# A change to a kernel

A Trainium2 kernel in raw Bass. Each change is traced through the code before it is run; then its result is given, and at the end why.

## The inputs

From the reference program:

~~~python
kernel_name = 'mk_vit_tower_d1_tok_img256_r4_06f017'
~~~

The reference program's inputs, by name, type and shape:

~~~text
x: float32 [32, 3, 64, 64]
L0_tok_W: float32 [64, 768]
L0_tok_b: float32 [64]
L0_attn_ln_g: float32 [64]
L0_attn_ln_b: float32 [64]
L0_attn_w_qkv: float32 [64, 768]
L0_attn_w_out: float32 [256, 64]
L0_attn_b_out: float32 [64]
L0_attn_res_kernel: float32 [8, 1, 33, 1]
L0_ffn_Wg: float32 [64, 8]
L0_ffn_bg: float32 [8]
L0_ffn_W1: float32 [8, 64, 128]
L0_ffn_b1: float32 [8, 128]
L0_ffn_W2: float32 [8, 128, 64]
L0_ffn_b2: float32 [8, 64]
~~~

## The kernel

This version passes the check below. Parts that the changes do not touch are left out, as marked.

~~~python
from contextlib import ExitStack
import numpy as np
import concourse.bass as bass
from concourse import mybir
F32 = mybir.dt.float32
BF16 = mybir.dt.bfloat16
F16 = mybir.dt.float16
ALU = mybir.AluOpType
ACT = mybir.ActivationFunctionType
AX = mybir.AxisListType.X
IMAGES = 32
TOKENS = 16
PADS = 112
ROWS = TOKENS + 1
PER_TILE = 7
TILES = -(-IMAGES // PER_TILE)
D = 64
HEADS = 8
DH = 32
CHUNKS = 6
EXPERTS = 8
HIDDEN = 128
ITERS = 6
EPS = 1e-5
BLOCKS = [min(PER_TILE, IMAGES - PER_TILE * t) for t in range(TILES)]
R = [ROWS * n for n in BLOCKS]
OFF = [ROWS * PER_TILE * t for t in range(TILES)]
RMAX = R[0]
ALL_ROWS = ROWS * IMAGES
C = HEADS * ROWS
WIDE = 128
ALPHA = 3.5
FAR = float(2.0 ** 100)
P128 = dict(tokw=CHUNKS * D, wvT=2 * D, woutbd=2 * 4 * D, w2=EXPERTS * D)
P65 = dict(wqk=2 * HEADS * DH, ln=2, wg=EXPERTS, w1=EXPERTS * HIDDEN)
P119 = dict(tokb=D, bout=D, toep=C)
CST = dict(ident=128, blocks=RMAX, wcol=ROWS, wsym=ROWS, eye=ROWS, selw=PER_TILE, winv=ROWS,
           before=EXPERTS * EXPERTS, farl=RMAX, farr=RMAX)
def starts(widths):
    out, at = {}, 0
    for name, w in widths.items():
        out[name] = (at, at + w)
        at += w
    return out, at
def vit_layer(nc, x_in, p128_in, p65_in, p119_in, b2_in, cst_in, out):
    with ExitStack() as ctx:
        def sb(name, shape, dt=F32):
            return ctx.enter_context(nc.sbuf_tensor(name, shape, dt))
        def sem(name):
            return ctx.enter_context(nc.semaphore(name))
        x_sb = sb("x_sb", [128, CHUNKS * ALL_ROWS])
        col128, n128 = starts(P128)
        col65, n65 = starts(P65)
        col119, n119 = starts(P119)
        colc, nc_ = starts(CST)
        p128 = sb("p128", [128, n128])
        p65 = sb("p65", [128, n65])
        p119 = sb("p119", [RMAX, n119])
        b2 = sb("b2", [128, D])
        cst = sb("cst", [128, nc_])
        def v128(name):
            return p128[:, col128[name][0]:col128[name][1]]
        def v65(name, rows=D):
            return p65[0:rows, col65[name][0]:col65[name][1]]
        def v119(name):
            return p119[:, col119[name][0]:col119[name][1]]
        def const(name, rows=128):
            return cst[0:rows, colc[name][0]:colc[name][1]]
        tokw = v128("tokw").rearrange("p (c e) -> p c e", c=CHUNKS)
        wvT = v128("wvT").rearrange("p (c e) -> p c e", c=2)
        woutbd = v128("woutbd").rearrange("p (c n) -> p c n", c=2)
        w2 = v128("w2").rearrange("p (e d) -> p e d", e=EXPERTS)
        wqk = v65("wqk", 128).rearrange("p (c m) -> p c m", c=4)
        wg = v65("wg", 128)
        w1 = v65("w1", 128).rearrange("p (e h) -> p e h", e=EXPERTS)
        toep = v119("toep").rearrange("p (h c) -> p h c", h=HEADS)
        ident = const("ident")
        h = sb("h", [RMAX, TILES, D])
        base = sb("base", [RMAX, TILES, D])
        h2 = sb("h2", [RMAX, TILES, D])
        conv = sb("conv", [RMAX, TILES, D])
        att = sb("att", [RMAX, D])
        res = sb("res", [RMAX, TILES, D])
        stats = sb("stats", [RMAX, TILES, 6])
        moments = sb("moments", [RMAX, TILES, 2])
        powarg = sb("powarg", [RMAX, TILES, 2])
        rstd = sb("rstd", [RMAX, TILES, 2])
        exponent = sb("exponent", [RMAX, 2])
        zero = sb("zero", [RMAX, HEADS])
        warm = sb("warm", [RMAX, 2])
        xc = sb("xc", [RMAX, TILES, D])
        xnT = sb("xnT", [128, ALL_ROWS])
        qT = sb("qT", [128, 2, 2, RMAX])
        kT = sb("kT", [128, 2, 2, 4, RMAX])
        wvo = sb("wvo", [128, HEADS * D])
        v = sb("v", [RMAX, TILES, HEADS * D])
        score = sb("score", [RMAX, 2, HEADS, ROWS])
        smax = sb("smax", [RMAX, 2, HEADS])
        e = sb("e", [RMAX, 2, HEADS, ROWS])
        z = sb("z", [RMAX, 2, HEADS])
        rz = sb("rz", [RMAX, 2, HEADS])
        a = sb("a", [RMAX, TILES, HEADS, ROWS])
        peaks = sb("peaks", [RMAX, 2, TILES])
        colw = sb("colw", [PER_TILE, TILES, HEADS, ROWS])
        peak = sb("peak", [RMAX, 2])
        peak2 = sb("peak2", [2, 1])
        peakd = sb("peakd", [2, 2])
        scale = sb("scale", [RMAX, 1])
        rscale = sb("rscale", [RMAX, 1])
        ones2 = sb("ones2", [2, RMAX])
        bd = sb("bd", [RMAX, TILES, 2, HEADS, WIDE], F16)
        bd2 = sb("bd2", [RMAX, TILES, 2, HEADS, WIDE], F16)
        aT = sb("aT", [RMAX, TILES, 2, HEADS, WIDE], F16)
        a16 = sb("a16", [RMAX, TILES, 2, HEADS, ROWS], F16)
        x16 = sb("x16", [RMAX, TILES, 2, HEADS, ROWS], F16)
        x2_16 = sb("x2_16", [RMAX, TILES, 2, HEADS, ROWS], F16)
        w16 = sb("w16", [RMAX, TILES, 2, HEADS, ROWS], F16)
        blocks16 = sb("blocks16", [RMAX, RMAX], F16)
        ident16 = sb("ident16", [128, 128], F16)
        v3 = sb("v3", [RMAX, TILES, 3, HEADS * D], BF16)
        vrest = sb("vrest", [RMAX, 2, HEADS * D])
        toepbd = sb("toepbd", [RMAX, HEADS, RMAX])
        xm = sb("xm", [RMAX, TILES, HEADS, ROWS])
        xe = sb("xe", [RMAX, TILES, HEADS, ROWS])
        xw = sb("xw", [RMAX, TILES, HEADS, ROWS])
        yv3 = sb("yv3", [RMAX, 2, 3, HEADS * D], BF16)
        yvrest = sb("yvrest", [RMAX, 2, HEADS * D])
        farl = sb("farl", [128, RMAX], BF16)
        farr = sb("farr", [128, 4, RMAX], BF16)
        zn = sb("zn", [RMAX, TILES, D])
        zT = sb("zT", [128, TILES, RMAX])
        gate = sb("gate", [RMAX, EXPERTS])
        ahead = sb("ahead", [RMAX, 2, EXPERTS, EXPERTS])
        rank = sb("rank", [RMAX, EXPERTS])
        pick = sb("pick", [RMAX, TILES, EXPERTS])
        pickT = sb("pickT", [128, 2, RMAX])
        pickTb = sb("pickTb", [128, 2, RMAX], BF16)
        onehot = sb("onehot", [128, EXPERTS, HIDDEN], BF16)
        hid = sb("hid", [HIDDEN, 2, EXPERTS, RMAX])
        hidm = sb("hidm", [HIDDEN, 2, EXPERTS, RMAX])
        ps = ctx.enter_context(nc.psum_tensor("ps", [128, 8, 512], F32))
        def bank(b, rows, cols):
            return ps[0:rows, b, 0:cols]
        B_EMB, B_QK, B_V = 0, 1, 2
        B_COLS, AT_COLS = 0, D
        B_SCORE = 3
        B_XT, B_GRAM = 5, 5
        B_AT = 6
        B_WVO, B_PEAK, B_TOEP, B_IDLE = 3, 0, 1, 7
        def B_ITER(t): return 2 + t
        def B_YV(t): return t % 2
        def B_FFN(t): return t % 2
        B_ATT, B_MISC, B_UP, B_PICK = 2, 3, 4, 6
        x_in_sem = [sem(f"x_loaded{t}") for t in range(TILES)]
        tokw_loaded, wv_loaded, p65_loaded = sem("tokw_loaded"), sem("wv_loaded"), sem("p65_loaded")
        p119_loaded, cst_loaded, ffn_loaded = sem("p119_loaded"), sem("cst_loaded"), sem("ffn_loaded")
        bias_loaded, tokb_loaded = sem("bias_loaded"), sem("tokb_loaded")
        stored = sem("stored")
        wvo_done, emb_done, xt_done, qk_done, v_done = (sem(n) for n in (
            "wvo_done", "emb_done", "xt_done", "qk_done", "v_done"))
        score_done, cols_done, gram_done, at_done = (sem(n) for n in (
            "score_done", "cols_done", "gram_done", "at_done"))
        toep_done, peakT_done, peakb_done = sem("toep_done"), sem("peakT_done"), sem("peakb_done")
        x2_done, prod_done = sem("x2_done"), sem("prod_done")
        yv_done, att_done, zt_done, gate_done = (sem(n) for n in ("yv_done", "att_done", "zt_done", "gate_done"))
        up_done, pickT_done, pickb_done, ffn_done = (sem(n) for n in (
            "up_done", "pickT_done", "pickb_done", "ffn_done"))
        dve_step = sem("dve_step")
        conv_read, base_complete = sem("conv_read"), sem("base_complete")
        setup_done, choose_step = sem("setup_done"), sem("choose_step")
        emb_read, arg_ready, xc_ready = sem("emb_read"), sem("arg_ready"), sem("xc_ready")
        k_ready, score_ready, score_read = sem("k_ready"), sem("score_ready"), sem("score_read")
        a_ready, abd_ready = sem("a_ready"), sem("abd_ready")
        peak_ready, peakd_ready = sem("peak_ready"), sem("peakd_ready")
        ah_ready = sem("ah_ready")
        abd_act_ready = sem("abd_act_ready")
        al_ready = sem("al_ready")
        x_ready, xbd_ready, w_ready, x2l_ready, x2bd_ready = (sem(n) for n in (
            "x_ready", "xbd_ready", "w_ready", "x2l_ready", "x2bd_ready"))
        xh_ready, x2h_ready = sem("xh_ready"), sem("x2h_ready")
        xe_ready, wh_ready = sem("xe_ready"), sem("wh_ready")
        xl_ready, wl_ready = sem("xl_ready"), sem("wl_ready")
        x2bd_act_ready = sem("x2bd_act_ready")
        v_cut, v_cut_step = sem("v_cut"), sem("v_cut_step")
        yv1_ready, yvrest_ready, yv2_ready, yv3_ready = (sem(n) for n in (
            "yv1_ready", "yvrest_ready", "yv2_ready", "yv3_ready"))
        h2_read, arg2_ready, zn_ready = sem("h2_read"), sem("arg2_ready"), sem("zn_ready")
        gate_read, pick_ready, pickT_ready, hidm_ready, res_ready = (sem(n) for n in (
            "gate_read", "pick_ready", "pickT_ready", "hidm_ready", "res_ready"))
        wvo_ready, xnT_ready, qk_ready, v_ready, e_ready = (sem(n) for n in (
            "wvo_ready", "xnT_ready", "qk_ready", "v_ready", "e_ready"))
        cols_ready, gram_read, at_ready = sem("cols_ready"), sem("gram_read"), sem("at_ready")
        zT_ready, hid_ready = sem("zT_ready"), sem("hid_ready")
        xbd_act_ready = sem("xbd_act_ready")
        pool_setup, rstd_ready, rstd2_ready, base_ready, base_step = (sem(n) for n in (
            "pool_setup", "rstd_ready", "rstd2_ready", "base_ready", "base_step"))
        def x_tile(t, c):
            at = CHUNKS * OFF[t] + c * R[t]
            return x_sb[:, at:at + R[t]]
        def blocks(t, ap):
            return ap[:, :, None, :].broadcast_to([R[t], ap.shape[1], BLOCKS[t], ROWS])
        def mask(t, heads=HEADS):
            m = const("blocks", R[t])[:, 0:R[t]].rearrange("p (g c) -> p g c", c=ROWS)
            return m[:, None, :, :].broadcast_to([R[t], heads, BLOCKS[t], ROWS])
        def spread(engine_tt, dst, src, t, n):
            r = slice(0, R[t])
            shape = [R[t], 2 * HEADS, n, ROWS]
            m = blocks16[r, 0:n * ROWS].rearrange("p (g c) -> p g c", c=ROWS)
            return engine_tt(
                dst[r, t, :, :, 0:n * ROWS].rearrange("p s h (g c) -> p (s h) g c", c=ROWS),
                src[r, t].rearrange("p s h c -> p (s h) c")[:, :, None, :].broadcast_to(shape),
                m[:, None, :, :].broadcast_to(shape), ALU.mult)
        def by_image(ap):
            return ap.rearrange("p h (g c) -> p h g c", c=ROWS)
        ACT_BLOCKS = [2] * (TILES - 1) + [1]
        block = ctx.enter_context(nc.Block())
        fills = [("exponent", exponent[:], -0.5), ("xnT", xnT[:], 0.0), ("p65", p65[D:, :], 0.0),
                 ("wvo", wvo[D:, :], 0.0), ("kT", kT[:], 0.0),
                 ("peaks", peaks[:], 0.0), ("ones2", ones2[:], 1.0), ("zero", zero[:], 0.0),
                 ("b2", b2[:], 0.0), ("pickT", pickT[:], 0.0),
                 ("pickTb", pickTb[:], 0.0),
                 ("bd", bd[:, 0:TILES - 1, :, :, RMAX:], 0.0), ("bd", bd[:, TILES - 1, :, :, R[-1]:], 0.0),
                 ("aT", aT[:, 0:TILES - 1, :, :, RMAX:], 0.0), ("aT", aT[:, TILES - 1, :, :, R[-1]:], 0.0),
                 ("v", v[64:RMAX, TILES - 1, :], 0.0), ("base", base[64:RMAX, TILES - 1, :], 0.0),
                 ("bd2", bd2[:, 0:TILES - 1, :, :, RMAX:], 0.0), ("bd2", bd2[:, TILES - 1, :, :, R[-1]:], 0.0),
                 ("zT", zT[D:, :, :], 0.0), ("zT", zT[D:D + 1, :, :], 1.0)]
        def filled(name):
            return max(n + 1 for n, fill in enumerate(fills) if fill[0] == name)
        @block.sync
        def _(sp):
            sp.dma_start(p128[:, 0:CHUNKS * D], p128_in[:, 0:CHUNKS * D]).then_inc(tokw_loaded, 16)
            for t in range(TILES):
                cols = slice(CHUNKS * OFF[t], CHUNKS * (OFF[t] + R[t]))
                sp.dma_start(x_sb[:, cols], x_in[:, cols]).then_inc(x_in_sem[t], 16)
            sp.dma_start(p119[:, D:], p119_in[:, D:]).then_inc(p119_loaded, 16)
            sp.dma_start(p65[0:D, col65["w1"][0]:], p65_in[0:D, col65["w1"][0]:]).then_inc(ffn_loaded, 16)
            sp.dma_start(p128[:, col128["w2"][0]:], p128_in[:, col128["w2"][0]:]).then_inc(ffn_loaded, 16)
            sp.wait_ge(pool_setup, filled("p65"))
            bias_row = slice(col65["wg"][0], n65)
            sp.dma_start(p65[D:D + 1, bias_row], p65_in[D:D + 1, bias_row]).then_inc(bias_loaded, 16)
            sp.wait_ge(pool_setup, filled("b2"))
            sp.dma_start(b2[0:EXPERTS, :], b2_in).then_inc(bias_loaded, 16)
            for t in range(TILES):
                sp.wait_ge(res_ready, t + 1)
                sp.dma_start(out[OFF[t]:OFF[t] + R[t], :], res[0:R[t], t, :]).then_inc(stored, 16)
            sp.wait_ge(stored, 16 * TILES)
        @block.gpsimd
        def _(pool):
            def fill(n):
                if n:
                    pool.wait_ge(pool_setup, n)
                nc.gpsimd.memset(fills[n][1], fills[n][2]).then_inc(pool_setup, 1)
            def rstd_of(t):
                r = slice(0, R[t])
                pool.wait_ge(arg_ready, 2 * (t + 1))
                nc.gpsimd.tensor_tensor(rstd[r, t, :], powarg[r, t, :], exponent[r, :],
                                        ALU.pow).then_inc(rstd_ready, 1)
            first = filled("kT")
            for n in range(first):
                fill(n)
            def base_of(t):
                r = slice(0, R[t])
                if t == 0:
                    pool.wait_ge(p119_loaded, 16)
                pool.wait_ge(xc_ready, 2 * (t + 1))
                nc.gpsimd.tensor_tensor(base[r, t, :], h[r, t, :], v119("bout")[r, :],
                                        ALU.add).then_inc(base_step, 1)
                pool.wait_ge(base_step, t + 1)
                nc.gpsimd.tensor_tensor(base[r, t, :], base[r, t, :], h2[r, t, :],
                                        ALU.add).then_inc(base_ready, 1)
            def cut_v(t):
                r = slice(0, R[t])
                no_v = zero[r, 0:1].broadcast_to([R[t], HEADS * D])
                pool.wait_ge(v_ready, t + 1)
                nc.gpsimd.tensor_tensor(v3[r, t, 0], v[r, t], no_v, ALU.add).then_inc(v_cut_step, 1)
                pool.wait_ge(v_cut_step, 3 * t + 1)
                nc.gpsimd.tensor_tensor(vrest[r, t % 2], v[r, t], v3[r, t, 0], ALU.subtract).then_inc(v_cut_step, 1)
                pool.wait_ge(v_cut_step, 3 * t + 2)
                nc.gpsimd.tensor_tensor(v3[r, t, 1], vrest[r, t % 2], no_v, ALU.add).then_inc(v_cut_step, 1)
                pool.wait_ge(v_cut_step, 3 * t + 3)
                nc.gpsimd.tensor_tensor(v3[r, t, 2], vrest[r, t % 2], v3[r, t, 1], ALU.subtract).then_inc(v_cut, 1)
            pool.wait_ge(pool_setup, first)
            rstd_of(0)
            for s in range(TILES + 1):
                if s + 1 < TILES:
                    rstd_of(s + 1)
                if s == 0:
                    for n in range(first, len(fills)):
                        fill(n)
                    pool.wait_ge(pool_setup, len(fills))
                if s >= 1:
                    cut_v(s - 1)
            for t in range(TILES):
                base_of(t)
            def second_x(t, count):
                pool.wait_ge(xh_ready, count)
                nc.gpsimd.tensor_tensor(x16[0:R[t], t, 1], xm[0:R[t], t], x16[0:R[t], t, 0], ALU.subtract
                                        ).then_inc(xl_ready, 1)
            def less_eye(t):
                eye = const("eye", R[t])[:, None, :].broadcast_to([R[t], HEADS, ROWS])
                nc.gpsimd.tensor_tensor(xe[0:R[t], t], xm[0:R[t], t], eye, ALU.subtract).then_inc(xe_ready, 1)
            for t in range(TILES):
                second_x(t, t + 1)
                less_eye(t)
            with pool.Fori(0, ITERS) as it:
                for t in range(TILES):
                    pool.wait_ge(w_ready, it * TILES + (t + 1))
                    nc.gpsimd.tensor_tensor(w16[0:R[t], t, 0], xw[0:R[t], t],
                                            zero[0:R[t], :, None].broadcast_to([R[t], HEADS, ROWS]), ALU.add
                                            ).then_inc(wh_ready, 1)
                    pool.wait_ge(wh_ready, it * TILES + (t + 1))
                    nc.gpsimd.tensor_tensor(w16[0:R[t], t, 1], xw[0:R[t], t], w16[0:R[t], t, 0], ALU.subtract
                                            ).then_inc(wl_ready, 1)
                for t in range(TILES):
                    second_x(t, it * TILES + (TILES + t + 1))
                    less_eye(t)
            pool.wait_ge(conv_read, 1)
            pool.wait_ge(base_ready, TILES)
            nc.gpsimd.tensor_tensor(base[:, :, :], base[:, :, :], conv[:, :, :], ALU.add).then_inc(base_complete, 1)
            def third_yv(t):
                r, p = slice(0, R[t]), t % 2
                pool.wait_ge(yv2_ready, t + 1)
                nc.gpsimd.tensor_tensor(yv3[r, p, 2], yvrest[r, p], yv3[r, p, 1], ALU.subtract
                                        ).then_inc(yv3_ready, 1)
            third_yv(0)
            third_yv(1)
            for t in range(TILES):
                r = slice(0, R[t])
                pool.wait_ge(arg2_ready, t + 1)
                nc.gpsimd.tensor_tensor(rstd[r, t, 0:1], powarg[r, t, 0:1], exponent[r, 0:1],
                                        ALU.pow).then_inc(rstd2_ready, 1)
                if t + 2 < TILES:
                    third_yv(t + 2)
        @block.scalar
        def _(act):
            act.dma_start(p119[:, 0:D], p119_in[:, 0:D]).then_inc(tokb_loaded, 16)
            act.dma_start(cst[:, :], cst_in).then_inc(cst_loaded, 16)
            early = slice(0, col65["w1"][0])
            act.dma_start(p65[0:D, early], p65_in[0:D, early]).then_inc(p65_loaded, 16)
            wv = slice(col128["wvT"][0], col128["w2"][0])
            act.dma_start(p128[:, wv], p128_in[:, wv]).then_inc(wv_loaded, 16)
            ln = v65("ln")
            act.wait_ge(pool_setup, filled("exponent"))
            nc.scalar.activation(warm[:, :], exponent[:, :], ACT.Exp)
            def turned(t):
                if t == 0:
                    act.wait_ge(p65_loaded, 16)
                    act.wait_ge(pool_setup, filled("xnT"))
                act.wait_ge(xt_done, t + 1)
                cols = slice(OFF[t], OFF[t] + R[t])
                nc.scalar.activation(
                    xnT[0:D, cols].rearrange("p (n s) -> p n s", s=ROWS)[:, :, 1:ROWS],
                    bank(B_XT, D, R[t]).rearrange("p (n s) -> p n s", s=ROWS)[:, :, 1:ROWS],
                    ACT.Identity, bias=ln[:, 1:2], scale=ln[:, 0:1]).then_inc(xnT_ready, 1)
            def q_k_out(t):
                p = t % 2
                if t == 0:
                    act.wait_ge(pool_setup, filled("kT"))
                    act.wait_ge(wvo_done, 1)
                    nc.scalar.copy(wvo[0:D, :], bank(B_WVO, D, HEADS * D)).then_inc(wvo_ready, 1)
                act.wait_ge(qk_done, t + 1)
                if t >= 2:
                    act.wait_ge(score_done, 2 * (t - 1))
                nc.scalar.activation(qT[:, p, :, 0:R[t]],
                                     bank(B_QK, 128, 2 * R[t]).rearrange("p (c n) -> p c n", c=2),
                                     ACT.Copy, scale=DH ** -0.5).then_inc(qk_ready, 1)
                for j in range(4):
                    rows = slice(DH * j, DH * j + DH)
                    nc.scalar.copy(kT[rows, p, :, j, 0:R[t]],
                                   ps[rows, B_QK, 2 * R[t]:4 * R[t]].rearrange("p (c n) -> p c n", c=2)
                                   ).then_inc(qk_ready, 1)
            def v_out(t):
                r = slice(0, R[t])
                act.wait_ge(v_done, t + 1)
                nc.scalar.copy(v[r, t, :], bank(B_V, R[t], HEADS * D)).then_inc(v_ready, 1)
            def softmax_exp(t):
                act.wait_ge(score_ready, t + 1)
                nc.scalar.activation(e[0:R[t], t % 2], score[0:R[t], t % 2], ACT.Exp).then_inc(e_ready, 1)
            def first_a(t):
                act.wait_ge(a_ready, 2 * t + 1)
                nc.scalar.copy(a16[0:R[t], t, 0], a[0:R[t], t]).then_inc(ah_ready, 1)
            def spread_last(dst, src, t):
                r = slice(0, R[t])
                for g in range(BLOCKS[t] - ACT_BLOCKS[t], BLOCKS[t]):
                    last = nc.scalar.activation(
                        dst[r, t, :, :, ROWS * g:ROWS * g + ROWS].rearrange("p s h c -> p (s h) c"),
                        src[r, t].rearrange("p s h c -> p (s h) c"), ACT.Copy,
                        scale=const("blocks", R[t])[:, ROWS * g:ROWS * g + 1])
                return last
            def spread_a(t):
                if t == 0:
                    act.wait_ge(cst_loaded, 16)
                act.wait_ge(al_ready, t + 1)
                spread_last(bd, a16, t).then_inc(abd_act_ready, 1)
            def columns_out(t):
                act.wait_ge(cols_done, t + 1)
                nc.scalar.copy(colw[0:BLOCKS[t], t], ps[0:BLOCKS[t], B_COLS, AT_COLS:AT_COLS + C].rearrange(
                    "p (h c) -> p h c", c=ROWS)).then_inc(cols_ready, 1)
            def gram_out(t):
                act.wait_ge(gram_done, t + 1)
                nc.scalar.copy(xm[0:R[t], t], bank(B_GRAM, R[t], C).rearrange(
                    "p (h c) -> p h c", c=ROWS)).then_inc(gram_read, 1)
            def turned_a(t, part):
                if t == 0 and part == 0:
                    act.wait_ge(pool_setup, filled("aT"))
                act.wait_ge(at_done, 2 * t + part + 1)
                nc.scalar.copy(aT[0:R[t], t, part, :, 0:R[t]],
                               ps[0:R[t], B_AT + part, :].bitcast(F16).rearrange("p (h n) -> p h n", h=HEADS)[:, :, 0:R[t]]
                               ).then_inc(at_ready, 1)
            for s in range(TILES + 2):
                if s < TILES:
                    turned(s)
                if s >= 2:
                    spread_a(s - 2)
                if 1 <= s <= TILES:
                    softmax_exp(s - 1)
                if s >= 2:
                    columns_out(s - 2)
                    gram_out(s - 2)
                    turned_a(s - 2, 0)
                if s < TILES:
                    q_k_out(s)
                if 1 <= s <= TILES:
                    first_a(s - 1)
                if s >= 2:
                    turned_a(s - 2, 1)
                if s < TILES:
                    v_out(s)
            def first_x(t, count):
                act.wait_ge(x_ready, count)
                nc.scalar.copy(x16[0:R[t], t, 0], xm[0:R[t], t]).then_inc(xh_ready, 1)
            def spread_x(t, count):
                act.wait_ge(xl_ready, count)
                spread_last(bd, x16, t).then_inc(xbd_act_ready, 1)
            def first_x2(t, count):
                r = slice(0, R[t])
                act.wait_ge(w_ready, count)
                nc.scalar.activation(x2_16[r, t, 0], ps[r, B_ITER(t), 0:C].rearrange("p (h c) -> p h c", c=ROWS),
                                     ACT.Copy, scale=-1.0 / 7.0).then_inc(x2h_ready, 1)
            def spread_x2(t, count):
                act.wait_ge(x2l_ready, count)
                spread_last(bd2, x2_16, t).then_inc(x2bd_act_ready, 1)
            for t in range(TILES):
                first_x(t, t + 1)
                if t >= 1:
                    spread_x(t - 1, t)
            act.wait_ge(toep_done, 1)
            nc.scalar.copy(conv[:, :, :], bank(B_TOEP, RMAX, TILES * D).rearrange("p (t d) -> p t d", t=TILES)
                           ).then_inc(conv_read, 1)
            with act.Fori(0, ITERS) as it:
                for t in range(TILES):
                    first_x2(t, it * TILES + (t + 1))
                    if t == 0:
                        spread_x(TILES - 1, it * TILES + TILES)
                    else:
                        spread_x2(t - 1, it * TILES + t)
                for t in range(TILES):
                    first_x(t, it * TILES + (TILES + t + 1))
                    if t == 0:
                        spread_x2(TILES - 1, it * TILES + TILES)
                    else:
                        spread_x(t - 1, it * TILES + (TILES + t))
            def first_yv(t):
                act.wait_ge(yv_done, t + 1)
                if t >= 2:
                    act.wait_ge(att_done, t - 1)
                nc.scalar.activation(yv3[0:R[t], t % 2, 0], bank(B_YV(t), R[t], HEADS * D), ACT.Copy,
                                     scale=1.0 / ALPHA).then_inc(yv1_ready, 1)
            def second_yv(t):
                act.wait_ge(yvrest_ready, t + 1)
                nc.scalar.copy(yv3[0:R[t], t % 2, 1], yvrest[0:R[t], t % 2]).then_inc(yv2_ready, 1)
            def gelu(t, half):
                act.wait_ge(up_done, 2 * t + half + 1)
                if t >= 2 and half == 0:
                    act.wait_ge(hidm_ready, 2 * (t - 1))
                nc.scalar.activation(hid[:, t % 2, 4 * half:4 * half + 4, 0:R[t]],
                                     bank(B_UP + half, HIDDEN, 4 * R[t]).rearrange("p (e n) -> p e n", e=4),
                                     ACT.Gelu).then_inc(hid_ready, 1)
            def pick_out(t):
                p = t % 2
                act.wait_ge(pickT_done, t + 1)
                if t >= 2:
                    act.wait_ge(ffn_done, t - 1)
                src = bank(B_MISC, EXPERTS, R[t])
                nc.scalar.copy(pickTb[0:EXPERTS, p, 0:R[t]], src).then_inc(pickT_ready, 1)
                nc.scalar.copy(pickT[0:EXPERTS, p, 0:R[t]], src).then_inc(pickT_ready, 1)
            def z_out(t):
                act.wait_ge(zt_done, t + 1)
                nc.scalar.copy(zT[0:D, t, 0:R[t]], bank(B_MISC, D, R[t])).then_inc(zT_ready, 1)
            first_yv(0)
# ... lines 491 to 507 left out
        def _(dve):
            steps = [0]
            def own(instruction):
                steps[0] += 1
                instruction.then_inc(dve_step, 1)
                dve.wait_ge(dve_step, steps[0])
            tt, ts, stt = nc.vector.tensor_tensor, nc.vector.tensor_scalar, nc.vector.scalar_tensor_tensor
            def layernorm_stats(t, src):
                r = slice(0, R[t])
                own(nc.vector.bn_stats(stats[r, t, :], src))
                own(nc.vector.bn_aggr(moments[r, t, :], stats[r, t, :]))
            def masks():
                dve.wait_ge(cst_loaded, 16)
                nc.vector.tensor_copy(farl[:, :], const("farl")).then_inc(setup_done, 1)
                nc.vector.tensor_copy(farr[:, :, :], const("farr")[:, None, :].broadcast_to([128, 4, RMAX])
                                      ).then_inc(setup_done, 1)
                nc.vector.tensor_copy(blocks16[:, :], const("blocks", RMAX)).then_inc(setup_done, 1)
                nc.vector.tensor_copy(ident16[:, :], ident).then_inc(setup_done, 1)
            def other_constants():
                nc.vector.tensor_copy(onehot[:, :, :],
                                      ident[:, 0:EXPERTS][:, :, None].broadcast_to([128, EXPERTS, HIDDEN])).then_inc(setup_done, 1)
                dve.wait_ge(p119_loaded, 16)
                tt(by_image(toepbd[:, :, :]), blocks(0, toep), mask(0), ALU.mult).then_inc(setup_done, 1)
            def embed(t):
                r = slice(0, R[t])
                if t == 0:
                    dve.wait_ge(tokb_loaded, 16)
                dve.wait_ge(emb_done, t + 1)
                tt(h[r, t, :], bank(B_EMB, R[t], D), v119("tokb")[r, :], ALU.add).then_inc(emb_read, 1)
                dve.wait_ge(emb_read, t + 1)
                layernorm_stats(t, h[r, t, :])
                ts(powarg[r, t, 0:1], moments[r, t, 1:2], EPS, None, ALU.add).then_inc(arg_ready, 1)
                ts(powarg[r, t, 1:2], moments[r, t, 1:2], 1.0 + EPS, EPS * EPS, ALU.mult, ALU.add
                   ).then_inc(arg_ready, 1)
            def normalise(t):
                r = slice(0, R[t])
                dve.wait_ge(rstd_ready, t + 1)
                ts(xc[r, t, :], h[r, t, :], moments[r, t, 0:1], rstd[r, t, 1:2], ALU.subtract, ALU.mult
                   ).then_inc(xc_ready, 1)
                ts(h2[r, t, :], h[r, t, :], moments[r, t, 0:1], rstd[r, t, 0:1], ALU.subtract, ALU.mult
                   ).then_inc(xc_ready, 1)
# ... lines 549 to 576 left out
            def spread_a(t):
                r = slice(0, R[t])
                if t == 0:
                    dve.wait_ge(setup_done, 4)
                dve.wait_ge(ah_ready, t + 1)
                tt(a16[r, t, 1], a[r, t], a16[r, t, 0], ALU.subtract).then_inc(al_ready, 1)
                dve.wait_ge(al_ready, t + 1)
                spread(tt, bd, a16, t, BLOCKS[t] - ACT_BLOCKS[t]).then_inc(abd_ready, 1)
# ... lines 585 to 587 left out
            for s in range(TILES + 2):
# ... lines 589 to 598 left out
                if 1 <= s <= TILES:
                    if s == 1:
                        dve.wait_ge(pool_setup, filled("peaks"))
                    softmax(s - 1)
            def column_peaks(tiles, rows):
                n = len(tiles)
                t0 = tiles[0]
                own(tt(colw[0:rows, t0:t0 + n].rearrange("p t h c -> p (t h) c"),
                       colw[0:rows, t0:t0 + n].rearrange("p t h c -> p (t h) c"),
                       const("winv", rows)[:, None, :].broadcast_to([rows, n * HEADS, ROWS]), ALU.mult))
                own(nc.vector.tensor_reduce(peaks[0:rows, 1, t0:t0 + n],
                                            colw[0:rows, t0:t0 + n].rearrange("p t h c -> p t (h c)"),
                                            AX, ALU.max))
# ... lines 612 to 623 left out
            def new_x(t, count):
                r = slice(0, R[t])
                prod = ps[r, B_ITER(t), C:2 * C].rearrange("p (h c) -> p h c", c=ROWS)
                dve.wait_ge(prod_done, count)
                stt(xm[r, t], xm[r, t], 13.0 / 4.0, prod, ALU.mult, ALU.add).then_inc(x_ready, 1)
            def spread_x(t, count):
                dve.wait_ge(xl_ready, count)
                spread(tt, bd, x16, t, BLOCKS[t] - ACT_BLOCKS[t]).then_inc(xbd_ready, 1)
            def new_w(t, count):
                r = slice(0, R[t])
                dve.wait_ge(x2_done, count)
                dve.wait_ge(xe_ready, count)
                stt(xw[r, t], ps[r, B_ITER(t), 0:C].rearrange("p (h c) -> p h c", c=ROWS), 2.0 / 49.0, xe[r, t],
                    ALU.mult, ALU.subtract).then_inc(w_ready, 1)
            def second_x2(t, count):
                r = slice(0, R[t])
                dve.wait_ge(x2h_ready, count)
                stt(x2_16[r, t, 1], ps[r, B_ITER(t), 0:C].rearrange("p (h c) -> p h c", c=ROWS), -1.0 / 7.0,
                    x2_16[r, t, 0], ALU.mult, ALU.subtract).then_inc(x2l_ready, 1)
            def spread_x2(t, count):
                dve.wait_ge(x2l_ready, count)
                spread(tt, bd2, x2_16, t, BLOCKS[t] - ACT_BLOCKS[t]).then_inc(x2bd_ready, 1)
# ... lines 646 to 670 left out
            def rest_of_yv(t):
                r = slice(0, R[t])
                p = t % 2
                dve.wait_ge(yv1_ready, t + 1)
                if t >= 2:
                    dve.wait_ge(yv3_ready, t - 1)
                stt(yvrest[r, p], bank(B_YV(t), R[t], HEADS * D), 1.0 / ALPHA, yv3[r, p, 0], ALU.mult, ALU.subtract
                    ).then_inc(yvrest_ready, 1)
            def attention_out(t):
                r = slice(0, R[t])
                dve.wait_ge(att_done, t + 1)
                nc.vector.tensor_reduce(att[r], bank(B_ATT, R[t], 3 * D).rearrange("p (j d) -> p d j", j=3),
                                        AX, ALU.add).then_inc(h2_read, 1)
                dve.wait_ge(h2_read, t + 1)
                if t == 0:
                    dve.wait_ge(base_complete, 1)
                own(tt(h2[r, t, :], base[r, t, :], att[r], ALU.add))
                layernorm_stats(t, h2[r, t, :])
                ts(powarg[r, t, 0:1], moments[r, t, 1:2], EPS, None, ALU.add).then_inc(arg2_ready, 1)
            def normalise_h2(t):
                r = slice(0, R[t])
                dve.wait_ge(rstd2_ready, t + 1)
                ts(zn[r, t, :], h2[r, t, :], moments[r, t, 0:1], rstd[r, t, 0:1], ALU.subtract, ALU.mult
                   ).then_inc(zn_ready, 1)
# ... lines 695 to 710 left out
            def pick_hidden(t, half):
                p = t % 2
                dve.wait_ge(pickb_done, 2 * t + half + 1)
                dve.wait_ge(hid_ready, 2 * t + half + 1)
                if t >= 2:
                    dve.wait_ge(ffn_done, t - 1)
                tt(hidm[:, p, 4 * half:4 * half + 4, 0:R[t]], hid[:, p, 4 * half:4 * half + 4, 0:R[t]],
                   bank(B_PICK + half, HIDDEN, 4 * R[t]).rearrange("p (e n) -> p e n", e=4), ALU.mult
                   ).then_inc(hidm_ready, 1)
            def result(t):
                r = slice(0, R[t])
                dve.wait_ge(ffn_done, t + 1)
                tt(res[r, t, :], h2[r, t, :], bank(B_FFN(t), R[t], D), ALU.add).then_inc(res_ready, 1)
# ... lines 724 to 739 left out
        def _(pe):
            mm = nc.tensor.matmul
            def parts_product(out, stationary, moving):
                steps = [(stationary[:, i], moving[:, j]) for i in range(stationary.shape[1])
                         for j in range(moving.shape[1])]
                for i, (lhsT, rhs) in enumerate(steps):
                    last = mm(out, lhsT, rhs, start=(i == 0), stop=(i == len(steps) - 1))
                return last
            def w_v_w_out():
                pe.wait_ge(wv_loaded, 16)
                for c in range(2):
                    last = mm(ps[0:D, B_WVO, c * 4 * D:(c + 1) * 4 * D], wvT[:, c, :], woutbd[:, c, :],
                              start=True, stop=True)
                last.then_inc(wvo_done, 1)
            def embed(t):
                pe.wait_ge(x_in_sem[t], 16)
                if t == 0:
                    pe.wait_ge(tokw_loaded, 16)
                if t >= 1:
                    pe.wait_ge(emb_read, t)
                if t >= 4:
                    pe.wait_ge(cols_ready, t - 3)
                for c in range(CHUNKS):
                    last = mm(bank(B_EMB, R[t], D), x_tile(t, c), tokw[:, c, :],
                              start=(c == 0), stop=(c == CHUNKS - 1))
                last.then_inc(emb_done, 1)
            def turn(t):
                pe.wait_ge(xc_ready, 2 * t + 1)
                if t == 0:
                    pe.wait_ge(cst_loaded, 16)
                if t >= 3:
                    pe.wait_ge(gram_read, t - 2)
                nc.tensor.transpose(bank(B_XT, D, R[t]), xc[0:R[t], t, :], ident[0:R[t], 0:R[t]]
                                    ).then_inc(xt_done, 1)
            def project(t):
                cols = xnT[:, OFF[t]:OFF[t] + R[t]]
                pe.wait_ge(xnT_ready, t + 1)
                if t == 0:
                    pe.wait_ge(p65_loaded, 16)
                    pe.wait_ge(pool_setup, filled("wvo"))
                if t >= 1:
                    pe.wait_ge(qk_ready, 5 * t)
# ... lines 782 to 790 left out
            def scores(t):
# ... lines 792 to 795 left out
                for c in range(2):
# ... lines 797 to 799 left out
                    mm(out.rearrange("p (h n) -> p h n", h=4), farl[:, 0:R[t]], farr[:, :, 0:R[t]],
                       start=True, stop=False)
                    mm(out.rearrange("p (h n) -> p h n", h=4), qT[:, p, c, 0:R[t]], kT[:, p, c, :, 0:R[t]],
                       start=False, stop=True).then_inc(score_done, 1)
            def gram(t):
# ... lines 805 to 811 left out
                if t == 0:
                    pe.wait_ge(pool_setup, filled("bd"))
                if t >= 1:
                    pe.wait_ge(gram_read, t)
# ... lines 816 to 822 left out
            def turn_a(t):
                r = slice(0, R[t])
                for part in range(2):
                    if t >= 1:
                        pe.wait_ge(at_ready, 2 * (t - 1) + part + 1)
                    out16 = ps[:, B_AT + part, :].bitcast(F16).rearrange("p (h n) -> p h n", h=HEADS)
                    for k in range(HEADS):
                        last = nc.tensor.transpose(out16[:, k, 0:R[t]], bd[r, t, part, k, :], ident16[r, r])
                    last.then_inc(at_done, 1)
            def convolution(heads):
                for k in heads:
                    last = mm(bank(B_TOEP, RMAX, TILES * D).rearrange("p (t d) -> p t d", t=TILES),
                              toepbd[:, k, :], v[:, :, k * D:(k + 1) * D], start=(k == 0), stop=(k == HEADS - 1))
                return last
            def keep_clock_up(n):
                for _ in range(n):
                    mm(bank(B_IDLE, 128, 512), xnT[:, 0:128], xnT[:, 0:512], start=True, stop=True)
            pe.wait_ge(pool_setup, filled("xnT"))
            keep_clock_up(2)
            embed(0)
# ... lines 843 to 866 left out
            pe.wait_ge(at_ready, 2 * TILES)
            pe.wait_ge(pool_setup, filled("bd2"))
            with pe.Fori(0, ITERS) as it:
                for t in range(TILES):
# ... lines 871 to 901 left out
            def a_times(t):
                r = slice(0, R[t])
                pe.wait_ge(yv3_ready, t + 1)
                if t >= 1:
                    pe.wait_ge(h2_read, t)
                steps = [(k, i) for k in range(HEADS) for i in range(2)]
                for n, (k, i) in enumerate(steps):
                    last = mm(bank(B_ATT, 128, 3 * D).rearrange("p (j d) -> p j d", j=3), aT[r, t, i, k],
                              yv3[r, t % 2, :, k * D:(k + 1) * D], start=(n == 0), stop=(n == len(steps) - 1))
                last.then_inc(att_done, 1)
            def turn_z(t):
                pe.wait_ge(zn_ready, t + 1)
                if t >= 1:
                    pe.wait_ge(pickT_ready, 2 * t)
                nc.tensor.transpose(bank(B_MISC, D, R[t]), zn[0:R[t], t, :], ident[0:R[t], 0:R[t]]
                                    ).then_inc(zt_done, 1)
            def gates(t):
                if t == 0:
                    pe.wait_ge(bias_loaded, 32)
                    pe.wait_ge(ffn_loaded, 32)
                    pe.wait_ge(pool_setup, filled("zT"))
                pe.wait_ge(zT_ready, t + 1)
                mm(bank(B_MISC, R[t], EXPERTS), zT[:, t, 0:R[t]], wg, start=True, stop=True
                   ).then_inc(gate_done, 1)
            def up(t, half):
                if t >= 1:
                    pe.wait_ge(hid_ready, 2 * (t - 1) + half + 1)
                for k in range(4):
                    last = mm(ps[:, B_UP + half, k * R[t]:(k + 1) * R[t]], w1[:, 4 * half + k, :],
                              zT[:, t, 0:R[t]], start=True, stop=True)
                last.then_inc(up_done, 1)
            def turn_picks(t):
                pe.wait_ge(pick_ready, t + 1)
                nc.tensor.transpose(bank(B_MISC, EXPERTS, R[t]), pick[0:R[t], t, :], ident[0:R[t], 0:R[t]]
                                    ).then_inc(pickT_done, 1)
            def picks(t):
                pe.wait_ge(pickT_ready, 2 * t + 1)
                for half in range(2):
                    if t >= 1:
                        pe.wait_ge(hidm_ready, 2 * (t - 1) + half + 1)
                    for k in range(4):
                        last = mm(ps[:, B_PICK + half, k * R[t]:(k + 1) * R[t]], onehot[:, 4 * half + k, :],
                                  pickTb[:, t % 2, 0:R[t]], start=True, stop=True)
                    last.then_inc(pickb_done, 1)
            def down(t):
                out = bank(B_FFN(t), R[t], D)
                pe.wait_ge(yvrest_ready, min(t + 3, TILES))
                pe.wait_ge(pickT_ready, 2 * t + 2)
                mm(out, pickT[:, t % 2, 0:R[t]], b2[:, :], start=True, stop=False)
                for k in range(EXPERTS):
                    if k % 4 == 0:
                        pe.wait_ge(hidm_ready, 2 * t + k // 4 + 1)
                    last = mm(out, hidm[:, t % 2, k, 0:R[t]], w2[:, k, :], start=False, stop=(k == EXPERTS - 1))
                last.then_inc(ffn_done, 1)
# ... lines 956 to 975 left out
def shape_constants():
# ... lines 977 to 999 left out
    for name, (lo, hi) in cols.items():
        out[:len(parts[name]), lo:hi] = parts[name]
    return out
def pack(rows, widths, parts):
    cols, n = starts(widths)
    out = np.zeros((rows, n), np.float32)
    for name, (lo, hi) in cols.items():
        out[:len(parts[name]), lo:hi] = parts[name]
    return out
def kernel(x, L0_tok_W, L0_tok_b, L0_attn_ln_g, L0_attn_ln_b, L0_attn_w_qkv, L0_attn_w_out, L0_attn_b_out,
           L0_attn_res_kernel, L0_ffn_Wg, L0_ffn_bg, L0_ffn_W1, L0_ffn_b1, L0_ffn_W2, L0_ffn_b2):
    import concourse.bacc as bacc
    from concourse.bass_utils import run_bass_kernel_spmd
    x, W, tok_b, g, b, w_qkv, w_out, b_out, rk, Wg, bg, W1, b1, W2, b2 = (np.asarray(i) for i in (
        x, L0_tok_W, L0_tok_b, L0_attn_ln_g, L0_attn_ln_b, L0_attn_w_qkv, L0_attn_w_out, L0_attn_b_out,
        L0_attn_res_kernel, L0_ffn_Wg, L0_ffn_bg, L0_ffn_W1, L0_ffn_b1, L0_ffn_W2, L0_ffn_b2))
# ... lines 1016 to 1037 left out
    p119 = pack(RMAX, P119, dict(
        tokb=np.broadcast_to(tok_b, (RMAX, D)), bout=np.broadcast_to(b_out, (RMAX, D)),
        toep=toep.reshape(RMAX, -1)))
    arrays = {"x_l": x_l, "p128": p128, "p65": p65, "p119": p119, "b2": np.ascontiguousarray(b2),
              "cst": shape_constants()}
    nc = bacc.Bacc("TRN2", target_bir_lowering=False, num_devices=1)
    args = [nc.dram_tensor(f"{n}_dram", a.shape, F32, kind="ExternalInput").ap() for n, a in arrays.items()]
    out = nc.dram_tensor("out_dram", [ALL_ROWS, D], F32, kind="ExternalOutput").ap()
# ... lines 1046 to 1050 left out
~~~

## The check

Each version is built for the chip and then run in the instruction-level simulator with its race detector on. The run must end, and the outputs must be finite and agree with the reference within bounds. A version can fail by a data race, a semaphore race, a deadlock, NaN or inf, wrong values, a read of memory that it has not written, or a refusal by the build. The simulator fills memory that was never written with NaN and refuses most reads of bytes that still belong to an earlier tile.

## Change 1, to the kernel above

~~~diff
--- before.py
+++ after.py
@@ -217,12 +217,11 @@
         fills = [("exponent", exponent[:], -0.5), ("xnT", xnT[:], 0.0), ("p65", p65[D:, :], 0.0),
                  ("wvo", wvo[D:, :], 0.0), ("kT", kT[:], 0.0),
                  ("peaks", peaks[:], 0.0), ("ones2", ones2[:], 1.0), ("zero", zero[:], 0.0),
-                 ("b2", b2[:], 0.0), ("pickT", pickT[:], 0.0),
-                 ("pickTb", pickTb[:], 0.0),
                  ("bd", bd[:, 0:TILES - 1, :, :, RMAX:], 0.0), ("bd", bd[:, TILES - 1, :, :, R[-1]:], 0.0),
                  ("aT", aT[:, 0:TILES - 1, :, :, RMAX:], 0.0), ("aT", aT[:, TILES - 1, :, :, R[-1]:], 0.0),
                  ("v", v[64:RMAX, TILES - 1, :], 0.0), ("base", base[64:RMAX, TILES - 1, :], 0.0),
                  ("bd2", bd2[:, 0:TILES - 1, :, :, RMAX:], 0.0), ("bd2", bd2[:, TILES - 1, :, :, R[-1]:], 0.0),
+                 ("b2", b2[:], 0.0), ("pickT", pickT[:], 0.0), ("pickTb", pickTb[:], 0.0),
                  ("zT", zT[D:, :, :], 0.0), ("zT", zT[D:D + 1, :, :], 1.0)]
         def filled(name):
             return max(n + 1 for n, fill in enumerate(fills) if fill[0] == name)
@@ -255,7 +254,7 @@
                 pool.wait_ge(arg_ready, 2 * (t + 1))
                 nc.gpsimd.tensor_tensor(rstd[r, t, :], powarg[r, t, :], exponent[r, :],
                                         ALU.pow).then_inc(rstd_ready, 1)
-            first = filled("kT")
+            first, second = filled("kT"), filled("aT")
             for n in range(first):
                 fill(n)
             def base_of(t):
@@ -284,10 +283,10 @@
             for s in range(TILES + 1):
                 if s + 1 < TILES:
                     rstd_of(s + 1)
-                if s == 0:
-                    for n in range(first, len(fills)):
+                if s < 2:
+                    for n in range((first, second)[s], (second, len(fills))[s]):
                         fill(n)
-                    pool.wait_ge(pool_setup, len(fills))
+                    pool.wait_ge(pool_setup, (second, len(fills))[s])
                 if s >= 1:
                     cut_v(s - 1)
             for t in range(TILES):
~~~

### Trace

1. The hunks.
- Hunk 1 moves the fills of `b2`, `pickT`, `pickTb` from positions 9 to 11 to behind `bd2`. Every `filled(name)` value on `pool_setup` from position 9 to 19 shifts.
- Hunk 2 adds `second = filled("aT")`.
- Hunk 3 splits the late fills on GpSimd: `first..second` at s=0, `second..len(fills)` at s=1, each followed by a wait on `pool_setup`.

2. New counts. exponent 1, xnT 2, p65 3, wvo 4, kT 5, peaks 6, ones2 7, zero 8, bd 9 and 10, aT 11 and 12, v 13, base 14, bd2 15 and 16, b2 17, pickT 18, pickTb 19, zT 20 and 21. So first=5, second=12, len=21. At s=0, n runs 5..11 and the wait is 12. At s=1, n runs 12..20 and the wait is 21. `fill(n)` waits for `pool_setup >= n` before its memset, so each count is reached by one increment only. No printed wait on `pool_setup` uses a literal; all go through `filled`, except Pool's own.

3. New Pool order: fills 0..4, rstd_of(0), rstd_of(1), fills 5..11, rstd_of(2), fills 12..20, wait 21, cut_v(0), rstd_of(3), cut_v(1), rstd_of(4), cut_v(2), cut_v(3), cut_v(4). Fills 12..20 now sit behind rstd_of(2), which needs `arg_ready >= 6`, the DVE `embed(2)`.

4. Can this deadlock? A cycle needs DVE or PE `embed(2)` to sit behind a wait for a count above 12. The printed early waits are exponent 1, xnT 2, p65 3, wvo 4, kT 5, peaks 6, bd 10, aT 12, all met at s=0. `filled("b2")`=17 on SP comes after all the x loads were issued. `filled("bd2")`=16 precedes PE's Fori, and `filled("zT")`=21 is in `gates(0)`. Both come long after embedding. The PE and DVE loop orders (lines 589-598, 843-866) are left out.

5. The fill `v[64:119, 4, :]`, count 13. BLOCKS=[7,7,7,7,4], R[4]=68, so `v_out(4)` on ACT writes `v[0:68, 4]` and overlaps the fill on rows 64..67. `v_out` waits only for `v_done >= 5`. Is the fill ordered before it? ACT runs `turned(4)` earlier in s=4, waiting for `xt_done >= 5`. PE `turn(4)` waits for `xc_ready >= 9`. DVE `normalise(4)` waits for `rstd_ready >= 5`, which rstd_of(4) raises, and Pool issues that after its `wait_ge(pool_setup, 21)`. That chain closes it. In the passing code, `turned_a(0, 0)` waiting on `filled("aT")`=15 did not cover v (16) either, so no cover is lost there.

6. `convolution` on PE reads `v[:, :, ...]`, including rows 68..118 of tile 4 that only the fill writes. Its call is left out. PE carries the order from `turn(3)` on: `xc_ready >= 7` needs `rstd_ready >= 4`, rstd_of(3), issued after the wait for 21. The convolution also needs tile 4 of v, which comes after `turn(4)` by step 5, so it lies past that point.

7. `base[64:119, 4]`, count 14. Its writers `base_of(t)` and the final add are on Pool after the wait for 21. The Trainium skill, GPSIMD Engine Reference, warns that consecutive Pool instructions do not order the Q7 cores; the explicit semaphore wait supplies the order here. `cut_v(0)` reads `zero` (8) after both waits.

8. `b2`. SP waits for `filled("b2")`=17 before the DMA into `b2[0:8]`, which overlaps the memset; the constant follows the move. PE `down` reads all 128 rows after `gates(0)` waits for `bias_loaded >= 32` and count 21. The two DMAs share `bias_loaded`, and only the full 32 is awaited.

9. `pickT` and `pickTb`, counts 18 and 19. ACT `pick_out` overwrites rows 0..7. Formerly ACT's wait for aT (15) covered both fills; now 12 does not. Does another edge? `pick_out(t)` waits for `pickT_done`, raised by `turn_picks`, which needs `pick_ready`, downstream of the gate matmul that waits for 21. Independently, ACT `turned(3)` inherits 21 through rstd_of(3). PE reads in `picks` and `down` follow `turn(3)` as well.

10. `bd2` pad columns, counts 15 and 16. The fills cover columns 119.. (68.. for tile 4); the spreads write columns below R[t], so they are disjoint. PE reads them after waiting for 16. The `bd` and `aT` pads stay in the s=0 batch, guarded by waits 10 and 12. `zT` rows 64.. are disjoint from `z_out`'s rows 0..63, and its two overlapping fills are chained by `fill`.

11. Weighing. No operand, shape or space changes. The riskiest access is ACT's `v_out(4)` over the later memset of v, closed by `pool.wait_ge(pool_setup, (second, len(fills))[s])` at s=1 ahead of rstd_of(3). The remaining doubt is an unseen early wait above 12. The printed lines point to a pass.

Verdict before the run: it passes the check (chance of passing: 90 in 100).

### Result

The version failed with a data race.

~~~text
RaceCondition: Serialization hazard (Pool instruction with Q7 core 4 writing SBUF partitions 64-79 then Pool instruction with Q7 core 0 writing SBUF partitions 64-79): the earlier instruction is Pool instruction #20 and engine Pool is only synchronized with Pool instructions through #19 when the current instruction issues; two Q7 cores both reading, or both writing, the same 16 SBUF partitions at the same time can corrupt data and hang the Pool engine (seen on trn2 hardware). Make the Pool engine wait for the earlier instruction's completion before it issues the current one.
Earlier instruction:
I-108 :  PL TensorTensor wait:S[arg_ready]>=6 out=[dt.float32@rstd_set+4:[[10, 119], [1, 2]]] in=[dt.float32@powarg_set+4:[[10, 119], [1, 2]], dt.float32@exponent_set:[[2, 119], [1, 2]]] op=AluOpType.pow  update:S[rstd_ready]++1
Current instruction:
I-110 :  PL Memset wait:S[pool_setup]>=12 out=[dt.float32@v_set+165888:[[2560, 55], [1, 512]]] mode=Const constant=0  update:S[pool_setup]++1
~~~

## Trying a fix

The earlier instruction, I-108, is `rstd_of(2)`: it waits for `arg_ready >= 6` and writes `rstd` from partition 0, so Q7 core 4 has partitions 64-79. The current one, I-110, is fill 12, `v[64:RMAX, TILES - 1, :]`. Its operand starts at partition 64, so core 0 writes 64-79. Its wait, `pool_setup >= 12`, covers fill 11 (#19), not `rstd_of(2)` (#20), which raises `rstd_ready`. Formerly fill 12 followed other fills; `range((first, second)[s], (second, len(fills))[s])` puts it directly behind `rstd_of(2)`. A repair can make Pool wait for `rstd_ready >= 3` before the second batch. Placed there, it keeps the split and fill order. The later fills from partition 64, `base` and `zT`, wait for the preceding memset, so they need no line.

~~~diff
--- before.py
+++ after.py
@@ -285,4 +285,5 @@
                     rstd_of(s + 1)
                 if s < 2:
+                    pool.wait_ge(rstd_ready, s + 2)
                     for n in range((first, second)[s], (second, len(fills))[s]):
                         fill(n)
~~~

At s=0 the wait asks for 2, raised by `rstd_of(0)` and `rstd_of(1)`; at s=1 it asks for 3, raised by `rstd_of(2)`. All are issued earlier on Pool, so the wait adds no cycle, and core 4 has finished before core 0 starts on partitions 64-79. Later `rstd_ready` increments are ordered after the wait on Pool. The remaining risk is a left-out wait or access that relied on the old fill counts. Chance of passing: 90 in 100.

The patched version passed the check.

The run confirms that the new wait removes the reported hazard without undoing the split; the patched version was not run on a chip. At s=1 it cures the fault. At s=0 the same line adds more order than needed: `fill(5)`, `peaks[:]`, starts at partition 0 like `rstd_of(1)`, so it gives up their possible overlap. A wait for 3 only at s=1 would do, though no run tried that.

## Why change 1 failed

The deciding rule comes from the message: two Q7 cores must not both read, or both write, the same 16 partitions at once, even in different tensors. The Trainium skill, GPSIMD Engine Reference, agrees that consecutive Pool instructions are no barrier between cores.

Before the change, `rstd_of(1)` was followed by `peaks[:]`, which starts at partition 0. The `v` fill waited on memsets issued after `rstd_of(1)`, which likely covered it. The message reports corruption and Pool hangs seen on trn2.

The trace in hindsight. Step 3 wrote out the deciding pair, "rstd_of(2), fills 12..20", and step 4 tested it only for deadlock. Step 5 asked of the `v` fill only whether it precedes `v_out(4)`, and answered "That chain closes it". No step asked what orders the fill after its new predecessor on Pool.

Step 2 noted that `fill(n)` waits for `pool_setup >= n`, but missed that count 12 is raised by a fill issued before `rstd_of(2)` and so says nothing about it. Step 7 cited the Q7 warning but applied it only to instructions after the wait for 21. The unchecked assumption was that Pool writes to different tensors need no order. Step 11 ranked the wrong risk first, and its claims that the remaining doubt lay in an unseen wait and that the printed lines point to a pass were false: the fault can be read from printed lines.

To carry over. When a change reorders GpSimd instructions, pair each instruction with the earlier Pool instructions that its waits may no longer cover, adjacent or not, and compare start partitions. Where two Q7 cores would both read, or both write, the same 16 partitions, even in different tensors, check that the later one waits, directly or through another engine's increment that follows such a wait, on an increment from the earlier one or from a Pool compute instruction after it, not on a count that older instructions already meet, or that an explicit Pool drain stands between them.
